# A change to a kernel

A Trainium2 kernel in raw Bass. Each change is traced through the code before it is run; then its result is given, and at the end why.

## The inputs

The reference program's inputs, by name, type and shape:

~~~text
x: float32 [64, 64, 128]
ctx_1024: float32 [64, 64, 128]
mask_Bx1x1xS2_bk0: bool [64, 1, 1, 64]
L0_xattn_Wq: float32 [128, 128]
L0_xattn_bq: float32 [128]
L0_xattn_Wk: float32 [128, 128]
L0_xattn_bk: float32 [128]
L0_xattn_Wv: float32 [128, 128]
L0_xattn_bv: float32 [128]
L0_ffn_Wr: float32 [8, 128]
L0_ffn_Wg: float32 [8, 128, 128]
L0_ffn_Wu: float32 [8, 128, 128]
L0_ffn_Wd: float32 [8, 128, 128]
L0_ffn_Sg: float32 [128, 128]
L0_ffn_Su: float32 [128, 128]
L0_ffn_Sd: float32 [128, 128]
L1_xattn_Wq: float32 [128, 128]
L1_xattn_bq: float32 [128]
L1_xattn_Wk: float32 [128, 128]
L1_xattn_bk: float32 [128]
L1_xattn_Wv: float32 [128, 128]
L1_xattn_bv: float32 [128]
L1_xattn_Wo: float32 [128, 128]
L1_xattn_bo: float32 [128]
L1_xattn_m_k: float32 [1, 64, 128]
L1_xattn_m_v: float32 [1, 64, 128]
L1_ffn_Wqkv: float32 [384, 128]
L1_ffn_bqkv: float32 [384]
L1_ffn_Wo: float32 [128, 128]
L1_ffn_bo: float32 [128]
L1_ffn_g1: float32 [128]
L1_ffn_be1: float32 [128]
L1_ffn_g2: float32 [128]
L1_ffn_be2: float32 [128]
L1_ffn_Wg: float32 [8, 128]
L1_ffn_W1: float32 [8, 128, 512]
L1_ffn_b1: float32 [8, 512]
L1_ffn_W2: float32 [8, 512, 128]
L1_ffn_b2: float32 [8, 128]
~~~

## The kernel

This version passes the check below. Parts that the changes do not touch are left out, as marked.

~~~python
from contextlib import ExitStack
import numpy as np
import concourse.bass as bass
from concourse import mybir
ALU = mybir.AluOpType
ACT = mybir.ActivationFunctionType
AX = mybir.AxisListType
F32 = mybir.dt.float32
BF16 = mybir.dt.bfloat16
U8 = mybir.dt.uint8
P = 128
S = 64
B = 64
N = B * S
T = N // P
GT = 4
GW = GT * P
G = T // GT
EPS = 1e-5
H = 16
DK = P // H
M = 64
# ... lines 23 to 28 stand in the diff
C_BQ, C_BK, C_XBQ, C_XBK, C_MBQ, C_MBK, C_HEAD = range(7)
C_HEAD4 = C_HEAD + 16
NCOLS = C_HEAD4 + 4
def wait(eng, sem, value):
    if isinstance(value, int) and value <= 0:
        return
    eng.wait_ge(sem, value)
def program(nc, x, ctxT, maskrow, wA, wB, wC, memT, mem, wF, w1, w2, b1, b2, rows, cols, out):
    with ExitStack() as ctx:
        def sb(name, shape, dt=F32):
            return ctx.enter_context(nc.sbuf_tensor(name, shape, dt))
        def sem(name):
            return ctx.enter_context(nc.semaphore(name))
        def pair(name):
            return [sem(f"{name}{i}") for i in range(2)]
        bank = ctx.enter_context(nc.psum_tensor("bank", [P, 8, 512], F32))
        X = sb("X", [P, T, P])
        wA_s = sb("wA_s", [P, 3, P])
        rows_s = sb("rows_s", [P, NROWS, P])
        cols_s = sb("cols_s", [P, NCOLS])
        ident = sb("ident", [P, P])
        neghalf = sb("neghalf", [P, GT])
        st = sb("st", [P, 2, GT, 6])
        lsum = sb("lsum", [P, 2, GT, 2])
        ldif = sb("ldif", [P, 2, GT])
        mean = sb("mean", [P, 2, GT])
        ve = sb("ve", [P, 2, GT])
        rstd = sb("rstd", [P, 2, GT])
        xn = sb("xn", [P, 2, GT, P])
        xnT = sb("xnT", [P, 2, GW])
        ctxb = sb("ctxb", [P, 2, GW])
        qT = sb("qT", [P, 2, GW])
        kT = sb("kT", [P, 2, GW])
        vS = sb("vS", [P, 2, GT, P])
        mx = sb("mx", [P, 2, GT])
        ss = sb("ss", [P, 2, GT, S])
        pbd = sb("pbd", [P, 2, GT, P])
        pT = sb("pT", [P, 2, GT, P])
        rs = sb("rs", [P, 2, GT])
        ri = sb("ri", [P, 2, GT])
        NE = E + 1
        big = sb("big", [P, E * 4 * P])
# ... lines 71 to 74 left out
        desc = sb("desc", [P, GT, E])
        le = sb("le", [P, 2, GT, E])
        r8 = [sb(f"r8{i}", [P, GT, E]) for i in range(4)]
        r1 = [sb(f"r1{i}", [P, GT]) for i in range(6)]
        comb = sb("comb", [P, 2, GT, E])
        th = sb("th", [P, 2, GW])
        ga = sb("ga", [P, 2, GW])
        hT = sb("hT", [P, 2, GW])
# ... lines 83 to 94 left out
        csub = sb("csub", [P, 2, 4, P])
# ... lines 96 to 102 left out
        x3 = nc.dram_tensor("x3", (N, P), F32, kind="Internal").ap()
        x3_t = x3.rearrange("(t p) d -> p t d", p=P)
        wF_s = sb("wF_s", [P, 4 * P + E])
        at = [0]
        def part(shape):
            n = int(np.prod(shape))
            v = arena[:, at[0]:at[0] + n]
            at[0] += n
            names = "abcd"[:len(shape)]
            return v.rearrange(f"p ({' '.join(names)}) -> p {' '.join(names)}", **dict(zip(names, shape)))
        xg = part([2, GT, P])
        dbq = sb("dbq", [P, 4])
        q4 = part([2, H4, GW])
        v4 = sb("v4", [P, 2, GT, H4 * (D4 + 1)])
        dmx = sb("dmx", [P, 2, 8])
        dsub = part([2, 8, S])
# ... lines 119 to 132 stand in the diff
        id_zero, id_ready, const_ready = sem("id_zero"), sem("id_ready"), sem("const_ready")
# ... lines 134 to 147 stand in the diff
            for part in ahead:
                part(0, 0, 0)
            def call(g, par, half, half1, last=False):
                def nxt(k):
                    if not last:
                        ahead[k](g + 1, 1 - par, half1)
                main(g, par, half, nxt)
            call(0, 0, 0, 0)
            with eng.Fori(0, (G - 2) // 2) as i:
# ... lines 157 to 205 stand in the diff
                i = nc.tensor.transpose(bank[:, 0, t * P:(t + 1) * P], xn[:, par, t, :], ident[:])
            i.then_inc(n["tr"], 1)
        block = ctx.enter_context(nc.Block())
        @block.sync
        def _(sp):
# ... lines 211 to 213 left out
            def a_load(g, par, half):
# ... lines 215 to 217 left out
                sp.dma_start(ctxb[:, par, :], ctxT[:, bass.ds(g * GW, GW)]).then_inc(a["ctx"][par], 16)
            steps(sp, [a_load], lambda g, par, half, nxt: nxt(0))
            sp.dma_start(wB_s[:], wB).then_inc(wB_in, 16)
            sp.dma_start(wC_s[:], wC.rearrange("p (i d) -> p i d", i=4)).then_inc(wC_in, 16)
# ... lines 222 to 227 stand in the diff
                sp.dma_start(ctxb[:, par, :], ctxT[:, bass.ds(g * GW, GW)]).then_inc(c["ctx"][par], 16)
            def c_store(g, par, half, nxt):
                nxt(0)
                sp.wait_ge(c["xo"], g + 1)
# ... lines 232 to 239 stand in the diff
            def rows_of(dram, g, n):
# ... lines 241 to 259 stand in the diff
        @block.gpsimd
        def _(pool):
            nc.gpsimd.memset(ident[:], 0.0).then_inc(id_zero, 1)
            pool.wait_ge(id_zero, 1)
            nc.gpsimd.affine_select(out=ident[:], in_=ident[:], compare_op=ALU.not_equal, fill=1.0, base=0,
                                    pattern=[[-1, P]], channel_multiplier=1).then_inc(id_ready, 1)
            nc.gpsimd.memset(neghalf[:], -0.5).then_inc(const_ready, 1)
            nc.gpsimd.memset(pbd[:], 0.0).then_inc(const_ready, 1)
# ... lines 268 to 273 stand in the diff
            pool.wait_ge(const_ready, 3)
            for n in (a, b, c):
                steps(pool, [lambda g, par, half: pool_rstd(pool, n, g, par)], lambda g, par, half, nxt: nxt(0))
            pool.wait_ge(c["s"], 16 * G)
            nc.gpsimd.memset(dP[:], 0.0).then_inc(d["const"], 1)
# ... lines 279 to 293 stand in the diff
                dve.wait_ge(a["x"][par], 16 * (half + 1))
                layer_norm_rows(dve, a, g, par)
# ... lines 296 to 300 left out
            def a_main(g, par, half, nxt):
                dve.wait_ge(a["s"], g + 1)
                s = bank[:, 4, 0:GT * S].rearrange("p (t k) -> p t k", t=GT)
                nc.vector.tensor_reduce(mx[:, par, :], s, AX.X, ALU.max).then_inc(a["mx"], 1)
                dve.wait_ge(a["mx"], g + 1)
                wait(dve, a["exp"], g - 1)
                nc.vector.tensor_tensor(ss[:, par], s, mx[:, par, :].unsqueeze(2).to_broadcast([P, GT, S]),
# ... lines 308 to 318 stand in the diff
                    i = nc.vector.scalar_tensor_tensor(xt, bank[:, 6, t * P:(t + 1) * P], ri[:, par, t:t + 1], xt,
                                                       ALU.mult, ALU.add)
                i.then_inc(a["xo"], 1)
# ... lines 322 to 326 left out
            def b_logits(g, par, half):
                lg = bank[:, 1, 0:GT * E].rearrange("p (t e) -> p t e", t=GT)
                dve.wait_ge(b["logit"], g + 1)
                nc.vector.tensor_reduce(r1[0][:], lg, AX.X, ALU.max).then_inc(b["lmax"], 1)
# ... lines 331 to 336 left out
                def then(i):
                    step[0] += 1
                    i.then_inc(b["route"], 1)
                    dve.wait_ge(b["route"], ROUTE * g + step[0])
# ... lines 341 to 363 left out
                nc.vector.scalar_tensor_tensor(rest, one2, 0.5, e8, ALU.mult, ALU.mult).then_inc(b["route"], 1)
                dve.wait_ge(b["route"], ROUTE * g + ROUTE)
                nc.vector.tensor_tensor(comb[:, par], rest, spread(r), ALU.mult).then_inc(b["comb"], 1)
# ... lines 367 to 376 left out
                        nc.vector.scalar_tensor_tensor(xt, o, 0.5, xt, ALU.mult, ALU.add).then_inc(b["acc"], 1)
# ... lines 378 to 421 left out
                def part(g, par, half):
                    dve.wait_ge(c["qT"], g + 1)
                    wait(dve, c["s"], 16 * (g - 1))
                    for h in range(8 * k, 8 * k + 8):
                        i = nc.vector.tensor_scalar(qx[:, par, :, h * S:(h + 1) * S],
                                                    qT[:, par, :].rearrange("p (b s) -> p b s", b=NB),
                                                    cols_s[:, C_HEAD + h:C_HEAD + h + 1], None, ALU.mult)
                    if k:
                        i.then_inc(c["qx"], 1)
                return part
            def c_value(k):
                def part(g, par, half):
                    dve.wait_ge(c["v"], 2 * g + k + 1)
                    wait(dve, c["pv"], 16 * (g - 1))
                    nb = NB // 2
                    v = v1[0:S, par, k * nb:(k + 1) * nb, :].rearrange("p b (h d) -> p b h d", h=H)
                    bias = rows_s[0:S, R_XBV, :].rearrange("p (h d) -> p h d", h=H).unsqueeze(1)
                    for n in range(nb):
                        i = nc.vector.tensor_tensor(
                            v[:, n, :, 0:DK], bank[0:S, 0, n * P:(n + 1) * P].rearrange("p (h d) -> p h d", h=H),
                            rows_s[0:S, R_XBV, :].rearrange("p (h d) -> p h d", h=H), ALU.add)
                    i.then_inc(c["vS"], 1)
# ... lines 444 to 468 left out
                    nc.vector.tensor_reduce(cmx[:, j % 2, :], s, AX.X, ALU.max).then_inc(c["mx"], 1)
# ... lines 470 to 497 left out
            def d_value(g, par, half):
                dve.wait_ge(d["v"], g + 1)
                wait(dve, d["pv"], 4 * (g - 1))
                bias = rows_s[:, R_QKVBV, :].rearrange("p (h d) -> p h d", h=H4)
                for t in range(GT):
                    i = nc.vector.tensor_tensor(
# ... lines 504 to 509 stand in the diff
                    dve.wait_ge(d["s"], 2 * g + m + 1)
                    nc.vector.tensor_reduce(dmx[:, m, :], s, AX.X, ALU.max).then_inc(d["mx"], 1)
                    dve.wait_ge(d["mx"], 2 * g + m + 1)
                    wait(dve, d["exp"], 2 * g + m - 1)
# ... lines 514 to 519 stand in the diff
                    nc.vector.reciprocal(drv[:, m].rearrange("p (h t) -> p h t", h=2), o[:, :, :, D4]).then_inc(d["rv"], 1)
                    dve.wait_ge(d["rv"], 2 * g + m + 1)
                    wait(dve, d["otr"], g)
                    for h in range(2):
                        i = nc.vector.tensor_tensor(
                            dOa[:, :, (2 * m + h) * D4:(2 * m + h + 1) * D4], o[:, h, :, 0:D4],
# ... lines 526 to 586 stand in the diff
                act.wait_ge(a["tr"], g + 1)
                wait(act, a["q"], g - 1)
                nc.scalar.copy(xnT[:, par, :], bank[:, 0, :]).then_inc(a["xnT"], 1)
                act.wait_ge(a["k"], g + 1)
                nc.scalar.activation(kT[:, par, :], bank[:, 2, :], ACT.Identity,
                                     bias=cols_s[:, C_BK:C_BK + 1]).then_inc(a["kT"], 1)
            def a_qT(g, par, half):
                act.wait_ge(a["q"], g + 1)
                nc.scalar.activation(qT[:, par, :], bank[:, 1, :], ACT.Identity,
                                     bias=cols_s[:, C_BQ:C_BQ + 1]).then_inc(a["qT"], 1)
# ... lines 597 to 683 left out
            def d_qT(g, par, half):
# ... lines 685 to 688 left out
                                             scale=cols_s[:, C_HEAD4 + h:C_HEAD4 + h + 1])
                i.then_inc(d["qT"], 1)
# ... lines 691 to 696 stand in the diff
                    wait(act, d["ptr"], 4 * (g - 1) + 2 * m + 2)
                    for n in range(2):
                        h = slice(n * S, (n + 1) * S)
# ... lines 700 to 705 stand in the diff
                    wait(act, d["pv"], w - 1)
                    nc.scalar.copy(cPT[:, h % 2, :], bank[:, 6 + h % 2, :]).then_inc(d["pT"], 1)
# ... lines 708 to 711 left out
                nc.scalar.copy(cOT[:], bank[:, 2, :]).then_inc(d["oT"], 1)
                nxt(1)
            nc.scalar.activation(dbq[:], cols_s[:, C_HEAD4:C_HEAD4 + 4], ACT.Copy,
# ... lines 715 to 742 stand in the diff
                pe.wait_ge(a["xn"], g + 1)
                wait(pe, a["xnT"], g)
# ... lines 745 to 798 left out
                def down(u):
                    w, pu = NE * g + u, (par + u) % 2
                    pe.wait_ge(b["h"], w + 1)
                    wait(pe, b["acc"], w - 1)
                    for t in range(GT):
                        i = nc.tensor.matmul(bank[:, 6 + pu, t * P:(t + 1) * P], hT[:, pu, t * P:(t + 1) * P],
                                             wdown[:, u, :], start=True, stop=True)
                    i.then_inc(b["down"], 1)
# ... lines 807 to 839 left out
                def part(g, par, half):
                    pe.wait_ge(c["kT"], g + 1)
                    if k:
                        pe.wait_ge(c["vS"], 2 * g + 1)
                    for n in range(NB // 2):
                        m = (k * NB // 2 + n) * S
                        i = nc.tensor.matmul(bank[0:S, 0, n * P:(n + 1) * P], ctxb[:, par, m:m + S], wC_s[:, 2, :],
                                             start=True, stop=True)
                    i.then_inc(c["v"], 1)
# ... lines 849 to 956 left out
            def d_v(g, par, half):
                pe.wait_ge(d["qT"], g + 1)
                for t in range(GT):
# ... lines 960 to 965 stand in the diff
                for m in range(2):
                    for h in range(2):
                        for t in range(GT):
                            for n in range(2):
                                k = (2 * t + n) * S
                                i = nc.tensor.matmul(
# ... lines 972 to 982 stand in the diff
                                             v4[:, par, t, h * (D4 + 1):(h + 1) * (D4 + 1)], start=True, stop=True)
                    i.then_inc(d["pv"], 1)
# ... lines 985 to 997 left out
                pe.wait_ge(d["on"], 2 * g + 2)
                for t in range(GT):
# ... lines 1000 to 1064 stand in the diff
    a = {k: np.asarray(v) for k, v in inputs.items()}
    cat = lambda parts: np.ascontiguousarray(np.concatenate([p.reshape(P, -1) for p in parts], axis=1))
    bqkv = a["L1_ffn_bqkv"].reshape(3, P)
    arrays = {
# ... lines 1069 to 1075 left out
        "memT": np.ascontiguousarray(a["L1_xattn_m_k"][0].T),
        "mem": np.ascontiguousarray(a["L1_xattn_m_v"][0]),
# ... lines 1078 to 1084 stand in the diff
            a["L1_ffn_be1"], a["L1_ffn_g2"], a["L1_ffn_be2"]]).reshape(1, -1), (P, NROWS * P))),
        "cols": np.ascontiguousarray(np.stack([a["L0_xattn_bq"], a["L0_xattn_bk"], a["L1_xattn_bq"],
# ... lines 1087 to 1099 left out
~~~

## The check

Each version is built for the chip and then run in the instruction-level simulator with its race detector on. The run must end, and the outputs must be finite and agree with the reference within bounds. A version can fail by a data race, a semaphore race, a deadlock, NaN or inf, wrong values, a read of memory that it has not written, or a refusal by the build. The simulator fills memory that was never written with NaN and refuses most reads of bytes that still belong to an earlier tile. The race detector takes semaphore waits and drains, with what follows from them, as order. Queue order serves between TensorE's matmuls and transposes, except in the row-tile case below; on another engine it does not order a compute instruction's write after an earlier compute instruction's read, whatever the distance. It also counts as data races, when nothing orders them, two engines on one PSUM bank and 32-partition quadrant, reads included; two matmuls from different row tiles of one tiling mode into one bank and quadrant; and two Pool instructions in which different Q7 cores both read or both write the same 16 partitions, the cores being counted from each operand's start partition. A wait on an engine's compute instruction covers its earlier compute instructions. Most reads of SBUF or PSUM bytes last written under another tensor's name are refused, padding included.

## Change 1, to the kernel above

~~~diff
--- before.py
+++ after.py
@@ -23,6 +23,7 @@
 VW = DK + 1
 NEG = -1e30
 E = 8
+NT = T + E
 WQ, WK, WV = range(3)
 R_BV, R_XBV, R_XBO, R_QKVBV, R_BO, R_G1, R_BE1, R_G2, R_BE2 = range(9)
 NROWS = 9
@@ -119,14 +120,37 @@
         dP = part([16, P])
         drv = sb("drv", [P, 2, 8])
         dOa = sb("dOa", [P, GT, P])
-        z = sb("z", [P, GT, P])
+        z = ss[:].rearrange("p i t k -> p (i t k)").rearrange("p (t d) -> p t d", t=GT)
         ys = xg
-        mT = sb("mT", [P, GW])
-        b1_s = sb("b1_s", [P, 4 * E])
-        b2_s = sb("b2_s", [P, P])
+        yT = ga[:, 1, :]
+        mall = sb("mall", [P, T, E])
+        xs = nc.dram_tensor("xs", (NT * P, P), F32, kind="Internal").ap()
+        os = nc.dram_tensor("os", (NT * P, P), F32, kind="Internal").ap()
+        b1_s = part([E * 4 * P])
+        b2_s = hT[:].rearrange("p i w -> p (i w)")
+        before = sb("before", [P, P])
+        ones = sb("ones", [P, 2 * P])
+        zero = sb("zero", [P, P])
+        starts_i = sb("starts_i", [P, T], mybir.dt.int32)
+        starts = sb("starts", [P, T])
+        tiles_i = sb("tiles_i", [P, NT], mybir.dt.int32)
+        tiles = sb("tiles", [P, NT])
+        flat = csub[:].rearrange("p i u k -> p (i u k)")
+        cum, cumx, pos = [flat[:, i * E * T:(i + 1) * E * T].rearrange("p (e t) -> p e t", e=E) for i in range(3)]
+        big8 = th[:, 0, 0:NT * E].rearrange("p (j e) -> p j e", e=E)
+        n8 = [sb(f"n8{i}", [P, E]) for i in range(5)]
+        slotf = sb("slotf", [P, T])
+        slot = sb("slot", [P, T], mybir.dt.uint32)
+        tef = sb("tef", [P, NT])
+        te = sb("te", [P, NT], mybir.dt.int32)
+        xe = [xn[:, i, 0, :] for i in range(2)]
+        xeT = [xnT[:, i, 0:P] for i in range(2)]
+        he = [q4[:, i, 0, :] for i in range(2)]
+        heT = [q4[:, i, 1, :] for i in range(2)]
+        oe = [xn[:, i, 1, :] for i in range(2)]
         w1_s = big
         w2_s = part([E * 4 * P])
-        h4 = q4
+        og = big[:].rearrange("p (t d) -> p t d", t=T)
         yo = vS
         xr = pbd
         w_in = sem("w_in")
@@ -134,14 +158,20 @@
         def sems(prefix, names, **more):
             return {n: sem(f"{prefix}_{n}") for n in names.split()} | more
         wB_in, wC_in = sem("wB_in"), sem("wC_in")
-        LN = "bn ln rstd xn tr xnT "
-        a = sems("a", LN + "q k v qT kT vS s mx sub exp sum ri ptr pT o xo", x=pair("a_x"), ctx=pair("a_ctx"))
-        b = sems("b", LN + "logit lmax lsub lexp route comb gate up tanh act h down acc")
+        stats, scales = sem("stats"), sem("scales")
+        LN = "xn tr xnT "
+        a = sems("a", LN + "q k v qT kT vS s mx sub exp ri ptr pT o xo", ln=stats, rstd=scales, past=0,
+                 x=pair("a_x"), ctx=pair("a_ctx"))
+        b = sems("b", LN + "logit lmax lsub lexp route comb gate up tanh act h down acc", ln=stats, rstd=scales, past=G)
         c = sems("c", LN + "q k v mask qT kT vS s mx sub exp ptr pT pv oc bt rv on otr oT wo xa xo const memrow qx",
-                 ctx=pair("c_ctx"))
-        d = sems("d", LN + "q k v qT kT vS s mx sub exp ptr pT pv rv on otr oT wo z zb lg normed const bq", x=pair("d_x"))
-        dn = sems("dn", LN)
-        e = sems("e", LN + "ys logit route mtr mT bias yb up h down acc lg normed y", out=pair("e_out"), x=pair("e_x"))
+                 ln=stats, rstd=scales, past=2 * G, ctx=pair("c_ctx"))
+        d = sems("d", "ln rstd xnT q k v qT kT vS s mx sub exp ptr pT pv rv on otr oT wo z lg normed const bq ytr yT logit route ycopy",
+                 past=0, x=pair("d_x"))
+        dn = sems("dn", "ln rstd xn tr", past=0)
+        m = sems("m", "tr xT h hb htr hT up o", x=pair("m_x"), out=pair("m_out"))
+        r_step, r_sums, slots_ready = sem("r_step"), sem("r_sums"), sem("slots_ready")
+        xs_zero, xs_in, io_ready = sem("xs_zero"), sem("xs_in"), sem("io_ready")
+        e = sems("e", "add lg normed y", ln=stats, rstd=scales, past=3 * G, x=pair("e_x"), out=pair("e_out"), rows=pair("e_rows"))
         x3_out, wF_in = sem("x3_out"), sem("wF_in")
         x_t = x.rearrange("(t p) d -> p t d", p=P)
         def steps(eng, ahead, main):
@@ -157,49 +187,51 @@
                 call(2 * i + 1, 1, i, i + 1)
                 call(2 * i + 2, 0, i + 1, i + 1)
             call(G - 1, 1, (G - 1) // 2, None, last=True)
-        def layer_norm_stats(dve, done, g, par):
+        def tile_steps(eng, step):
+            for j in range(2):
+                step(j, j, 0, NT - j)
+            with eng.Fori(1, NT // 2 - 1) as i:
+                for j in range(2):
+                    step(2 * i + j, j, i, 3)
+            for j in range(NT - 2, NT):
+                step(j, j % 2, j // 2, NT - j)
+        def layer_norm_stats(dve, n, g, par, src):
+            def then(i, k):
+                i.then_inc(n["ln"], 1)
+                dve.wait_ge(n["ln"], 5 * (g + n["past"]) + k)
+            for t in range(GT):
+                i = nc.vector.bn_stats(st[:, par, t, :], src(t))
+            then(i, 1)
             even, odd = st[:, par, :, 1:3], st[:, par, :, 4:6]
             nc.vector.tensor_tensor(lsum[:, par], even, odd, ALU.add)
-            nc.vector.tensor_tensor(ldif[:, par], even[:, :, 0], odd[:, :, 0], ALU.subtract).then_inc(done, 1)
-            dve.wait_ge(done, 4 * g + 1)
+            then(nc.vector.tensor_tensor(ldif[:, par], even[:, :, 0], odd[:, :, 0], ALU.subtract), 2)
             nc.vector.tensor_scalar(mean[:, par], lsum[:, par, :, 0], 0.5, None, ALU.mult)
-            nc.vector.tensor_tensor(ldif[:, par], ldif[:, par], ldif[:, par], ALU.mult).then_inc(done, 1)
-            dve.wait_ge(done, 4 * g + 2)
-            nc.vector.scalar_tensor_tensor(ve[:, par], ldif[:, par], P / 4.0, lsum[:, par, :, 1],
-                                           ALU.mult, ALU.add).then_inc(done, 1)
-            dve.wait_ge(done, 4 * g + 3)
-            nc.vector.tensor_scalar(ve[:, par], ve[:, par], 1.0 / P, EPS, ALU.mult, ALU.add).then_inc(done, 1)
+            then(nc.vector.tensor_tensor(ldif[:, par], ldif[:, par], ldif[:, par], ALU.mult), 3)
+            then(nc.vector.scalar_tensor_tensor(ve[:, par], ldif[:, par], P / 4.0, lsum[:, par, :, 1],
+                                                ALU.mult, ALU.add), 4)
+            nc.vector.tensor_scalar(ve[:, par], ve[:, par], 1.0 / P, EPS, ALU.mult, ALU.add).then_inc(n["ln"], 1)
+            dve.wait_ge(n["rstd"], g + n["past"] + 1)
         def layer_norm_rows(dve, n, g, par, src=lambda g, t: X[:, g * GT + t, :]):
-            for t in range(GT):
-                i = nc.vector.bn_stats(st[:, par, t, :], src(g, t))
-            i.then_inc(n["bn"], 1)
-            dve.wait_ge(n["bn"], g + 1)
-            layer_norm_stats(dve, n["ln"], g, par)
-            dve.wait_ge(n["rstd"], g + 1)
+            layer_norm_stats(dve, n, g, par, lambda t: src(g, t))
             wait(dve, n["tr"], g - 1)
             for t in range(GT):
                 i = nc.vector.tensor_scalar(xn[:, par, t, :], src(g, t), mean[:, par, t:t + 1],
                                             rstd[:, par, t:t + 1], ALU.subtract, ALU.mult)
             i.then_inc(n["xn"], 1)
         def layer_norm_affine(dve, n, g, par, src, out_rows, r_gain, r_bias):
-            for t in range(GT):
-                i = nc.vector.bn_stats(st[:, par, t, :], src(t))
-            i.then_inc(n["bn"], 1)
-            dve.wait_ge(n["bn"], g + 1)
-            layer_norm_stats(dve, n["ln"], g, par)
-            dve.wait_ge(n["rstd"], g + 1)
+            layer_norm_stats(dve, n, g, par, src)
             for t in range(GT):
                 i = nc.vector.tensor_scalar(xn[:, par, t, :], src(t), mean[:, par, t:t + 1],
                                             rstd[:, par, t:t + 1], ALU.subtract, ALU.mult)
-            i.then_inc(n["xn"], 1)
-            dve.wait_ge(n["xn"], g + 1)
+            i.then_inc(n["lg"], 1)
+            dve.wait_ge(n["lg"], 2 * g + 1)
             nc.vector.tensor_tensor(xn[:, par], xn[:, par], rows_s[:, r_gain:r_gain + 1, :].to_broadcast([P, GT, P]),
                                     ALU.mult).then_inc(n["lg"], 1)
-            dve.wait_ge(n["lg"], g + 1)
+            dve.wait_ge(n["lg"], 2 * g + 2)
             nc.vector.tensor_tensor(out_rows, xn[:, par], rows_s[:, r_bias:r_bias + 1, :].to_broadcast([P, GT, P]),
                                     ALU.add).then_inc(n["normed"], 1)
         def pool_rstd(pool, n, g, par):
-            pool.wait_ge(n["ln"], 4 * (g + 1))
+            pool.wait_ge(n["ln"], 5 * (g + n["past"] + 1))
             nc.gpsimd.tensor_tensor(rstd[:, par, :], ve[:, par, :], neghalf[:], ALU.pow).then_inc(n["rstd"], 1)
         def transpose_xn(pe, n, g, par):
             for t in range(GT):
@@ -222,6 +254,9 @@
             sp.dma_start(memT_s[:], memT).then_inc(wC_in, 16)
             sp.dma_start(mem_s[M:P, :], mem).then_inc(wC_in, 16)
             sp.dma_start(maskb[:], bass.AP(maskrow.tensor, 0, [[0, P], [1, N]])).then_inc(wC_in, 16)
+            sp.wait_ge(const_ready, 3)
+            sp.dma_start(xs.rearrange("(j p) d -> p j d", p=P),
+                         zero[:].unsqueeze(1).to_broadcast([P, NT, P])).then_inc(xs_zero, 16)
             sp.wait_ge(a["o"], G)
             def c_load(g, par, half):
                 wait(sp, c["v"], 2 * g - 2)
@@ -232,8 +267,8 @@
                 sp.dma_start(x3_t[:, bass.ds(g * GT, GT), :], X[:, bass.ds(g * GT, GT), :]).then_inc(x3_out, 16)
             steps(sp, [c_load], c_store)
             sp.dma_start(wF_s[:], wF).then_inc(wF_in, 16)
-            sp.dma_start(b1_s[:], b1).then_inc(wF_in, 16)
-            sp.dma_start(b2_s[0:E, :], b2).then_inc(wF_in, 16)
+            sp.dma_start(b1_s, bass.AP(b1.tensor, 0, [[0, P], [1, 4 * E * P]])).then_inc(wF_in, 16)
+            sp.dma_start(b2_s, bass.AP(b2.tensor, 0, [[0, P], [1, E * P]])).then_inc(wF_in, 16)
             sp.dma_start(w1_s[:], w1).then_inc(wF_in, 16)
             sp.dma_start(w2_s[:], w2).then_inc(wF_in, 16)
             sp.wait_ge(x3_out, 16 * G)
@@ -241,19 +276,34 @@
                 return dram.rearrange("(b g t n) d -> n b g t d", b=B, g=G, n=2)[n][:, bass.ds(g, 1)].rearrange(
                     "b g t d -> b (g t) d")
             def d_load(g, par, half):
-                wait(sp, d["z"], g - 1)
+                wait(sp, d["ytr"], g - 1)
+                wait(sp, d["ycopy"], g - 1)
                 for n in range(2):
                     sp.dma_start(xg[n * S:(n + 1) * S, par], rows_of(x3, g, n)).then_inc(d["x"][par], 16)
             steps(sp, [d_load], lambda g, par, half, nxt: nxt(0))
+            def m_load(j, par, half):
+                wait(sp, m["tr"], j - 1)
+                sp.dma_start(xe[par], xs[bass.ds(j * P, P), :]).then_inc(m["x"][par], 16)
+            def m_store(j, par, half):
+                sp.wait_ge(m["o"], j + 1)
+                sp.dma_start(os[bass.ds(j * P, P), :], oe[par]).then_inc(m["out"][par], 16)
+            def m_step(j, par, half, left):
+                if left > 2:
+                    m_load(j + 2, par, half + 1)
+                m_store(j, par, half)
+            sp.wait_ge(xs_in, 16 * T)
+            m_load(0, 0, 0)
+            m_load(1, 1, 0)
+            tile_steps(sp, m_step)
+            def e_load(g, par, half):
+                wait(sp, e["y"], g - 1)
+                for n in range(2):
+                    sp.dma_start(xr[n * S:(n + 1) * S, par], rows_of(x3, g, n)).then_inc(e["x"][par], 16)
             def e_store(g, par, half, nxt):
                 nxt(0)
                 sp.wait_ge(e["y"], g + 1)
                 for n in range(2):
                     sp.dma_start(rows_of(out, g, n), yo[n * S:(n + 1) * S, par]).then_inc(e["out"][par], 16)
-            def e_load(g, par, half):
-                wait(sp, e["y"], g - 1)
-                for n in range(2):
-                    sp.dma_start(xr[n * S:(n + 1) * S, par], rows_of(x3, g, n)).then_inc(e["x"][par], 16)
             steps(sp, [e_load], e_store)
             for par in range(2):
                 sp.wait_ge(e["out"][par], 16 * G)
@@ -268,6 +318,16 @@
             for k in range(E):
                 i = nc.gpsimd.memset(desc[:, :, k:k + 1], float(E - k))
             i.then_inc(const_ready, 1)
+            nc.gpsimd.memset(zero[:], 0.0)
+            nc.gpsimd.memset(ones[:], 1.0).then_inc(io_ready, 1)
+            pool.wait_ge(io_ready, 1)
+            nc.gpsimd.affine_select(out=before[:], in_=ones[:, 0:P], compare_op=ALU.is_gt, fill=0.0, base=0,
+                                    pattern=[[1, P]], channel_multiplier=-1)
+            nc.gpsimd.iota(starts_i[:], pattern=[[P, T]], base=0, channel_multiplier=0)
+            nc.gpsimd.iota(tiles_i[:], pattern=[[1, NT]], base=0, channel_multiplier=0).then_inc(io_ready, 1)
+            pool.wait_ge(io_ready, 2)
+            nc.gpsimd.tensor_copy(starts[:], starts_i[:])
+            nc.gpsimd.tensor_copy(tiles[:], tiles_i[:]).then_inc(io_ready, 1)
             nc.gpsimd.memset(onesb[:], 1.0)
             nc.gpsimd.memset(v1[:], 1.0).then_inc(c["const"], 1)
             nc.gpsimd.memset(v4[:], 1.0).then_inc(d["const"], 1)
@@ -279,15 +339,27 @@
             def d_rstd(g, par, half, nxt):
                 nxt(0)
                 pool_rstd(pool, d, g, par)
+                pool.wait_ge(d["normed"], g + 1)
+                nc.gpsimd.tensor_copy(X[:, bass.ds(g * GT, GT), :], ys[:, par]).then_inc(d["ycopy"], 1)
             steps(pool, [lambda g, par, half: pool_rstd(pool, dn, g, par)], d_rstd)
-            def e_copy(g, par, half):
-                pool.wait_ge(d["normed"], g + 1)
-                wait(pool, e["tr"], g - 1)
-                nc.gpsimd.tensor_copy(ys[:, par], X[:, bass.ds(g * GT, GT), :]).then_inc(e["ys"], 1)
-            def e_rstd(g, par, half, nxt):
-                nxt(0)
-                pool_rstd(pool, e, g, par)
-            steps(pool, [e_copy], e_rstd)
+            pool.wait_ge(slots_ready, 1)
+            pool.wait_ge(xs_zero, 16)
+            pool.wait_ge(d["ycopy"], G)
+            for t in range(T):
+                pool.indirect_dma_start(xs, bass.IndirectOffsetOnAxis(ap=slot[:, t:t + 1], axis=0),
+                                        X[:, t, :], None).then_inc(xs_in, 16)
+            for par in range(2):
+                pool.wait_ge(m["out"][par], 16 * (NT // 2))
+            for g in range(G):
+                if g >= 2:
+                    pool.wait_ge(e["rows"][g % 2], 16 * GT * (g // 2))
+                for t in range(g * GT, (g + 1) * GT):
+                    pool.indirect_dma_start(og[:, t, :], None, os,
+                                            bass.IndirectOffsetOnAxis(ap=slot[:, t:t + 1], axis=0)
+                                            ).then_inc(e["rows"][g % 2], 16)
+                if g:
+                    pool_rstd(pool, e, g - 1, (g - 1) % 2)
+            pool_rstd(pool, e, G - 1, 1)
         @block.vector
         def _(dve):
             def a_norm(g, par, half):
@@ -308,11 +380,11 @@
                                         ALU.subtract).then_inc(a["sub"], 1)
                 nxt(0)
                 dve.wait_ge(a["exp"], g + 1)
-                nc.vector.tensor_reduce(rs[:, par, :], pbd[:, par], AX.X, ALU.add).then_inc(a["sum"], 1)
-                dve.wait_ge(a["sum"], g + 1)
+                nc.vector.tensor_reduce(rs[:, par, :], pbd[:, par], AX.X, ALU.add).then_inc(a["ri"], 1)
+                dve.wait_ge(a["ri"], 2 * g + 1)
                 nc.vector.reciprocal(ri[:, par, :], rs[:, par, :]).then_inc(a["ri"], 1)
                 nxt(1)
-                dve.wait_ge(a["ri"], g + 1)
+                dve.wait_ge(a["ri"], 2 * g + 2)
                 dve.wait_ge(a["o"], g + 1)
                 for t in range(GT):
                     xt = X[:, g * GT + t, :]
@@ -504,6 +576,22 @@
                         v4[:, par, t, :].rearrange("p (h d) -> p h d", h=H4)[:, :, 0:D4],
                         bank[:, 1, t * P:(t + 1) * P].rearrange("p (h d) -> p h d", h=H4), bias, ALU.add)
                 i.then_inc(d["vS"], 1)
+            def d_route(g):
+                lg = bank[:, 3, 0:GT * E].rearrange("p (t e) -> p t e", t=GT)
+                key = r8[0][:]
+                dve.wait_ge(d["logit"], g + 1)
+                nc.vector.tensor_reduce(r1[0][:], lg, AX.X, ALU.max).then_inc(d["route"], 1)
+                dve.wait_ge(d["route"], 5 * g + 1)
+                nc.vector.tensor_tensor(key, lg, r1[0][:].unsqueeze(2).to_broadcast([P, GT, E]),
+                                        ALU.is_equal).then_inc(d["route"], 1)
+                dve.wait_ge(d["route"], 5 * g + 2)
+                nc.vector.tensor_tensor(key, key, desc[:], ALU.mult).then_inc(d["route"], 1)
+                dve.wait_ge(d["route"], 5 * g + 3)
+                nc.vector.tensor_reduce(r1[1][:], key, AX.X, ALU.max).then_inc(d["route"], 1)
+                dve.wait_ge(d["route"], 5 * g + 4)
+                nc.vector.tensor_tensor(mall[:, bass.ds(g * GT, GT), :], key,
+                                        r1[1][:].unsqueeze(2).to_broadcast([P, GT, E]),
+                                        ALU.is_equal).then_inc(d["route"], 1)
             def d_main(g, par, half, nxt):
                 for m in range(2):
                     s = bank[:, 4 + m, :].rearrange("p (u k) -> p u k", k=S)
@@ -514,6 +602,8 @@
                     nc.vector.tensor_tensor(dsub[:, m], s, dmx[:, m, :].unsqueeze(2).to_broadcast([P, 8, S]),
                                             ALU.subtract).then_inc(d["sub"], 1)
                 nxt(0)
+                if not (isinstance(g, int) and g == 0):
+                    d_route(g - 1)
                 for m in range(2):
                     o = bank[:, 2 + m, 0:8 * (D4 + 1)].rearrange("p (h t d) -> p h t d", h=2, t=GT)
                     dve.wait_ge(d["pv"], 4 * g + 2 * m + 2)
@@ -526,61 +616,76 @@
                             drv[:, m, h * GT:(h + 1) * GT].unsqueeze(2).to_broadcast([P, GT, D4]), ALU.mult)
                     i.then_inc(d["on"], 1)
                 dve.wait_ge(d["wo"], g + 1)
-                nc.vector.tensor_tensor(z[:], xn[:, par], bank[:, 3, :].rearrange("p (t d) -> p t d", t=GT),
+                nc.vector.tensor_tensor(z, xn[:, par], bank[:, 3, :].rearrange("p (t d) -> p t d", t=GT),
                                         ALU.add).then_inc(d["z"], 1)
-                dve.wait_ge(d["z"], g + 1)
-                nc.vector.tensor_tensor(z[:], z[:], rows_s[:, R_BO:R_BO + 1, :].to_broadcast([P, GT, P]),
-                                        ALU.add).then_inc(d["zb"], 1)
-                dve.wait_ge(d["zb"], g + 1)
-                layer_norm_affine(dve, d, g, par, lambda t: z[:, t, :], X[:, bass.ds(g * GT, GT), :], R_G1, R_BE1)
+                dve.wait_ge(d["z"], 2 * g + 1)
+                nc.vector.tensor_tensor(z, z, rows_s[:, R_BO:R_BO + 1, :].to_broadcast([P, GT, P]),
+                                        ALU.add).then_inc(d["z"], 1)
+                dve.wait_ge(d["z"], 2 * g + 2)
+                layer_norm_affine(dve, d, g, par, lambda t: z[:, t, :], ys[:, par], R_G1, R_BE1)
                 nxt(1)
             steps(dve, [d_norm, d_value], d_main)
-            def e_logits(g, par, half):
-                lg = bank[:, 1, 0:GT * E].rearrange("p (t e) -> p t e", t=GT)
-                key = r8[0][:]
-                dve.wait_ge(e["logit"], g + 1)
-                wait(dve, e["acc"], E * (g - 1))
-                nc.vector.tensor_reduce(r1[0][:], lg, AX.X, ALU.max).then_inc(e["route"], 1)
-                dve.wait_ge(e["route"], 5 * g + 1)
-                nc.vector.tensor_tensor(key, lg, r1[0][:].unsqueeze(2).to_broadcast([P, GT, E]),
-                                        ALU.is_equal).then_inc(e["route"], 1)
-                dve.wait_ge(e["route"], 5 * g + 2)
-                nc.vector.tensor_tensor(key, key, desc[:], ALU.mult).then_inc(e["route"], 1)
-                dve.wait_ge(e["route"], 5 * g + 3)
-                nc.vector.tensor_reduce(r1[1][:], key, AX.X, ALU.max).then_inc(e["route"], 1)
-                dve.wait_ge(e["route"], 5 * g + 4)
-                nc.vector.tensor_tensor(le[:, par], key, r1[1][:].unsqueeze(2).to_broadcast([P, GT, E]),
-                                        ALU.is_equal).then_inc(e["route"], 1)
-            def e_bias(g, par, half):
-                y = X[:, bass.ds(g * GT, GT), :]
-                dve.wait_ge(e["bias"], g + 1)
-                dve.wait_ge(e["ys"], g + 1)
-                nc.vector.tensor_tensor(y, y, bank[:, 7, :].rearrange("p (t d) -> p t d", t=GT),
-                                        ALU.add).then_inc(e["yb"], 1)
+            d_route(G - 1)
+            count = [0]
+            def then(i):
+                count[0] += 1
+                i.then_inc(r_step, 1)
+                dve.wait_ge(r_step, count[0])
+            rank = bank[:, 0, 0:E * T].rearrange("p (e t) -> p e t", e=E)
+            total = bank[:, 1, 0:E * T]
+            has = mall[:].rearrange("p t e -> p e t")
+            n_e, used, upto, adjust, n_tmp = [v[:] for v in n8]
+            dve.wait_ge(r_sums, 2)
+            dve.wait_ge(io_ready, 3)
+            then(nc.vector.tensor_tensor_scan(cum[:].rearrange("p e t -> p (e t)"), ones[:, 0:E * T], total, 0.0,
+                                              ALU.mult, ALU.add))
+            then(nc.vector.tensor_tensor(cumx[:], cum[:], total.rearrange("p (e t) -> p e t", e=E), ALU.subtract))
+            then(nc.vector.tensor_tensor(n_e, cum[:, :, T - 1], cumx[:, :, 0], ALU.subtract))
+            then(nc.vector.tensor_tensor(pos[:], n_e.unsqueeze(2).to_broadcast([P, E, T]),
+                                         starts[:].unsqueeze(1).to_broadcast([P, E, T]), ALU.is_gt))
+            then(nc.vector.tensor_reduce(used, pos[:], AX.X, ALU.add))
+            then(nc.vector.tensor_tensor_scan(upto, ones[:, 0:E], used, 0.0, ALU.mult, ALU.add))
+            then(nc.vector.tensor_tensor(n_tmp, upto, used, ALU.subtract))
+            nc.vector.tensor_tensor(big8[:], upto.unsqueeze(1).to_broadcast([P, NT, E]),
+                                    tiles[:].unsqueeze(2).to_broadcast([P, NT, E]), ALU.is_le)
+            then(nc.vector.scalar_tensor_tensor(adjust, n_tmp, float(P), cumx[:, :, 0], ALU.mult, ALU.subtract))
+            nc.vector.tensor_reduce(tef[:], big8[:], AX.X, ALU.add)
+            then(nc.vector.tensor_tensor(pos[:], rank, cumx[:], ALU.add))
+            then(nc.vector.tensor_tensor(pos[:], pos[:], adjust.unsqueeze(2).to_broadcast([P, E, T]), ALU.add))
+            nc.vector.tensor_scalar(te[:], tef[:], float(E - 1), None, ALU.min)
+            then(nc.vector.tensor_tensor(pos[:], pos[:], has, ALU.mult))
+            then(nc.vector.tensor_reduce(slotf[:], pos[:].rearrange("p e t -> p t e"), AX.X, ALU.add))
+            nc.vector.tensor_copy(slot[:], slotf[:]).then_inc(slots_ready, 1)
+            dve.wait_ge(slots_ready, 1)
+            def m_hidden(j, par):
+                expert = dve.value_load(te[0:1, bass.ds(j, 1)], min_val=0, max_val=E - 1)
+                dve.wait_ge(m["h"], j + 1)
+                wait(dve, m["htr"], j - 1)
+                nc.vector.tensor_tensor(he[par], bank[:, 1 + par, :], b1_s[:, bass.ds(expert * 4 * P, 4 * P)],
+                                        ALU.add).then_inc(m["hb"], 1)
+            def m_output(j, par, half):
+                expert = dve.value_load(te[0:1, bass.ds(j, 1)], min_val=0, max_val=E - 1)
+                dve.wait_ge(m["up"], j + 1)
+                wait(dve, m["out"][par], 16 * half)
+                nc.vector.tensor_tensor(oe[par], bank[:, 5 + par, 0:P], b2_s[:, bass.ds(expert * P, P)],
+                                        ALU.add).then_inc(m["o"], 1)
+            def m_step(j, par, half, left):
+                if left > 1:
+                    m_hidden(j + 1, 1 - par)
+                m_output(j, par, half)
+            m_hidden(0, 0)
+            tile_steps(dve, m_step)
             def e_main(g, par, half, nxt):
-                for u in range(E):
-                    w = E * g + u
-                    if u == 0:
-                        dve.wait_ge(e["yb"], g + 1)
-                    dve.wait_ge(e["down"], w + 1)
-                    wait(dve, e["acc"], w)
-                    for t in range(GT):
-                        xt = X[:, g * GT + t, :]
-                        i = nc.vector.scalar_tensor_tensor(z[:, t, :] if u == E - 1 else xt,
-                                                           bank[:, 4 + u % 2, t * P:(t + 1) * P],
-                                                           le[:, par, t, u:u + 1], xt, ALU.mult, ALU.add)
-                    i.then_inc(e["acc"], 1)
-                    if u == 2:
-                        nxt(0)
-                    if u == 3:
-                        nxt(1)
-                dve.wait_ge(e["acc"], E * g + E)
-                wait(dve, e["out"][par], 32 * half)
+                dve.wait_ge(e["rows"][par], 16 * GT * (half + 1))
+                nc.vector.tensor_tensor(z, og[:, bass.ds(g * GT, GT), :], X[:, bass.ds(g * GT, GT), :],
+                                        ALU.add).then_inc(e["add"], 1)
+                dve.wait_ge(e["add"], g + 1)
                 layer_norm_affine(dve, e, g, par, lambda t: z[:, t, :], xn[:, par], R_G2, R_BE2)
                 dve.wait_ge(e["normed"], g + 1)
                 dve.wait_ge(e["x"][par], 32 * (half + 1))
+                wait(dve, e["out"][par], 32 * half)
                 nc.vector.tensor_tensor(yo[:, par], xn[:, par], xr[:, par], ALU.add).then_inc(e["y"], 1)
-            steps(dve, [e_logits, e_bias], e_main)
+            steps(dve, [], e_main)
         @block.scalar
         def _(act):
             def a_xT(g, par, half):
@@ -691,6 +796,10 @@
                 act.wait_ge(d["k"], g + 1)
                 nc.scalar.activation(kT[:, par, :], bank[:, 0, :], ACT.Identity,
                                      bias=cols_s[:, C_MBK:C_MBK + 1]).then_inc(d["kT"], 1)
+            def d_yT(g):
+                act.wait_ge(d["ytr"], g + 1)
+                wait(act, d["logit"], g)
+                nc.scalar.copy(yT, bank[:, 3, :]).then_inc(d["yT"], 1)
             def d_main(g, par, half, nxt):
                 for m in range(2):
                     act.wait_ge(d["sub"], 2 * g + m + 1)
@@ -700,6 +809,8 @@
                         i = nc.scalar.activation(dP[h, 8 * m:8 * m + 8, n * S:(n + 1) * S], dsub[h, m], ACT.Exp,
                                                  scale=D4 ** -0.5)
                     i.then_inc(d["exp"], 1)
+                if not (isinstance(g, int) and g == 0):
+                    d_yT(g - 1)
                 for h in range(H4):
                     w = 4 * g + h
                     act.wait_ge(d["ptr"], w + 1)
@@ -715,28 +826,20 @@
                                  scale=cols_s[:, C_MBQ:C_MBQ + 1]).then_inc(d["bq"], 1)
             act.wait_ge(d["bq"], 1)
             steps(act, [d_xT, d_qT], d_main)
-            def e_xT(g, par, half):
-                act.wait_ge(e["tr"], g + 1)
-                wait(act, e["up"], 4 * E * (g - 1))
-                nc.scalar.copy(xnT[:, par, :], bank[:, 0, :]).then_inc(e["xnT"], 1)
-            def e_mT(g, par, half):
-                act.wait_ge(e["mtr"], g + 1)
-                wait(act, e["bias"], g)
-                nc.scalar.copy(mT[0:E, :], bank[0:E, 0, :]).then_inc(e["mT"], 1)
-            def e_main(g, par, half, nxt):
-                for u in range(E):
-                    for k in range(4):
-                        w = 4 * (E * g + u) + k
-                        act.wait_ge(e["up"], w + 1)
-                        if k == 0:
-                            wait(act, e["down"], E * g + u - 1)
-                        nc.scalar.activation(h4[:, u % 2, k, :], bank[:, 2 + k % 2, :], ACT.Relu,
-                                             bias=b1_s[:, 4 * u + k:4 * u + k + 1]).then_inc(e["h"], 1)
-                    if u == 1:
-                        nxt(0)
-                    if u == 3:
-                        nxt(1)
-            steps(act, [e_xT, e_mT], e_main)
+            d_yT(G - 1)
+            def m_xT(j, par):
+                act.wait_ge(m["tr"], j + 1)
+                wait(act, m["h"], j - 1)
+                nc.scalar.copy(xeT[par], bank[:, 0, 0:P]).then_inc(m["xT"], 1)
+            def m_step(j, par, half, left):
+                act.wait_ge(m["htr"], j + 1)
+                wait(act, m["up"], j - 1)
+                nc.scalar.activation(heT[par], bank[:, 3 + par, :], ACT.Relu).then_inc(m["hT"], 1)
+                if left > 2:
+                    m_xT(j + 2, par)
+            m_xT(0, 0)
+            m_xT(1, 1)
+            tile_steps(act, m_step)
         @block.tensor
         def _(pe):
             def a_kv(g, par, half):
@@ -960,6 +1063,16 @@
                     i = nc.tensor.matmul(bank[:, 1, t * P:(t + 1) * P], xnT[:, par, t * P:(t + 1) * P],
                                          wF_s[:, 2 * P:3 * P], start=True, stop=True)
                 i.then_inc(d["v"], 1)
+            def d_router(g, par):
+                pe.wait_ge(d["normed"], g + 1)
+                for t in range(GT):
+                    i = nc.tensor.transpose(bank[:, 3, t * P:(t + 1) * P], ys[:, par, t, :], ident[:])
+                i.then_inc(d["ytr"], 1)
+                pe.wait_ge(d["yT"], g + 1)
+                for t in range(GT):
+                    i = nc.tensor.matmul(bank[:, 3, t * E:(t + 1) * E], yT[:, t * P:(t + 1) * P], wF_s[:, 4 * P:],
+                                         start=True, stop=True)
+                i.then_inc(d["logit"], 1)
             def d_main(g, par, half, nxt):
                 pe.wait_ge(d["kT"], g + 1)
                 wait(pe, d["sub"], 2 * g)
@@ -972,11 +1085,13 @@
                                     bank[n * S:(n + 1) * S, 4 + m, (h * GT + t) * S:(h * GT + t + 1) * S],
                                     q4[:, par, 2 * m + h, k:k + S], kT[:, par, k:k + S], start=True, stop=True)
                     i.then_inc(d["s"], 1)
+                if not (isinstance(g, int) and g == 0):
+                    d_router(g - 1, 1 - par)
                 def pv(h):
                     w = 4 * g + h
                     pe.wait_ge(d["pT"], w + 1)
                     pe.wait_ge(d["vS"], g + 1)
-                    wait(pe, d["z"], g)
+                    wait(pe, d["z"], 2 * g - 1)
                     for t in range(GT):
                         k = (h % 2 * GT + t) * (D4 + 1)
                         i = nc.tensor.matmul(bank[:, 2 + h // 2, k:k + D4 + 1], cPT[:, h % 2, t * P:(t + 1) * P],
@@ -1000,65 +1115,52 @@
                     i = nc.tensor.transpose(bank[:, 2, t * P:(t + 1) * P], dOa[:, t, :], ident[:])
                 i.then_inc(d["otr"], 1)
                 pe.wait_ge(d["oT"], g + 1)
+                wait(pe, d["route"], 5 * g)
                 for t in range(GT):
                     i = nc.tensor.matmul(bank[:, 3, t * P:(t + 1) * P], cOT[:, t * P:(t + 1) * P], wF_s[:, 3 * P:4 * P],
                                          start=True, stop=True)
                 i.then_inc(d["wo"], 1)
                 nxt(1)
             steps(pe, [d_turn, d_v], d_main)
-            pe.wait_ge(d["z"], G)
-            def e_turn(g, par, half):
-                pe.wait_ge(e["ys"], g + 1)
-                wait(pe, e["mT"], g)
-                for t in range(GT):
-                    i = nc.tensor.transpose(bank[:, 0, t * P:(t + 1) * P], ys[:, par, t, :], ident[:])
-                i.then_inc(e["tr"], 1)
-            def e_router(g, par, half):
-                pe.wait_ge(e["xnT"], g + 1)
-                wait(pe, e["route"], 5 * g)
-                for t in range(GT):
-                    i = nc.tensor.matmul(bank[:, 1, t * E:(t + 1) * E], xnT[:, par, t * P:(t + 1) * P],
-                                         wF_s[:, 4 * P:], start=True, stop=True)
-                i.then_inc(e["logit"], 1)
-            def e_bias(g, par, half):
-                pe.wait_ge(e["route"], 5 * (g + 1))
-                for t in range(GT):
-                    i = nc.tensor.transpose(bank[0:E, 0, t * P:(t + 1) * P], le[:, par, t, :], ident[:])
-                i.then_inc(e["mtr"], 1)
-                pe.wait_ge(e["mT"], g + 1)
-                wait(pe, e["yb"], g)
-                for t in range(GT):
-                    i = nc.tensor.matmul(bank[:, 7, t * P:(t + 1) * P], mT[0:E, t * P:(t + 1) * P], b2_s[0:E, :],
-                                         start=True, stop=True)
-                i.then_inc(e["bias"], 1)
-            def e_main(g, par, half, nxt):
-                def down(u):
-                    w = E * g + u
-                    pe.wait_ge(e["h"], 4 * (w + 1))
-                    wait(pe, e["acc"], w - 1)
-                    for t in range(GT):
-                        for k in range(4):
-                            i = nc.tensor.matmul(bank[:, 4 + u % 2, t * P:(t + 1) * P],
-                                                 h4[:, u % 2, k, t * P:(t + 1) * P],
-                                                 w2_s[:, (4 * u + k) * P:(4 * u + k + 1) * P],
-                                                 start=(k == 0), stop=(k == 3))
-                    i.then_inc(e["down"], 1)
-                for u in range(E):
-                    for k in range(4):
-                        w = 4 * (E * g + u) + k
-                        wait(pe, e["h"], w - 1)
-                        nc.tensor.matmul(bank[:, 2 + k % 2, :], w1_s[:, (4 * u + k) * P:(4 * u + k + 1) * P],
-                                         xnT[:, par, :], start=True, stop=True).then_inc(e["up"], 1)
-                    if u:
-                        down(u - 1)
-                    if u == 1:
-                        nxt(0)
-                    if u == 2:
-                        nxt(1)
-                    if u == 3:
-                        nxt(2)
-                down(E - 1)
-            steps(pe, [e_turn, e_router, e_bias], e_main)
+            d_router(G - 1, 1)
+            pe.wait_ge(d["route"], 5 * G)
+            pe.wait_ge(io_ready, 3)
+            has = mall[:].rearrange("p t e -> p e t")
+            for n, w in enumerate((before[:], ones[:, 0:P])):
+                nc.tensor.matmul(bank[:, n, 0:E * T], w, has, start=True, stop=True).then_inc(r_sums, 1)
+            pe.wait_ge(slots_ready, 1)
+            def m_turn(j, par, half):
+                pe.wait_ge(m["x"][par], 16 * (half + 1))
+                wait(pe, m["xT"], j)
+                nc.tensor.transpose(bank[:, 0, 0:P], xe[par], ident[:]).then_inc(m["tr"], 1)
+            def m_up(j, par):
+                expert = pe.value_load(te[0:1, bass.ds(j, 1)], min_val=0, max_val=E - 1)
+                pe.wait_ge(m["xT"], j + 1)
+                wait(pe, m["hb"], j - 1)
+                nc.tensor.matmul(bank[:, 1 + par, :], xeT[par], w1_s[:, bass.ds(expert * 4 * P, 4 * P)],
+                                 start=True, stop=True).then_inc(m["h"], 1)
+            def m_step(j, par, half, left):
+                pe.wait_ge(m["hb"], j + 1)
+                wait(pe, m["hT"], j - 1)
+                for k in range(4):
+                    i = nc.tensor.transpose(bank[:, 3 + par, k * P:(k + 1) * P], he[par][:, k * P:(k + 1) * P],
+                                            ident[:])
+                i.then_inc(m["htr"], 1)
+                if left > 1:
+                    m_up(j + 1, 1 - par)
+                if left > 2:
+                    m_turn(j + 2, par, half + 1)
+                expert = pe.value_load(te[0:1, bass.ds(j, 1)], min_val=0, max_val=E - 1)
+                pe.wait_ge(m["hT"], j + 1)
+                wait(pe, m["o"], j - 1)
+                for k in range(4):
+                    i = nc.tensor.matmul(bank[:, 5 + par, 0:P], heT[par][:, k * P:(k + 1) * P],
+                                         w2_s[:, bass.ds((expert * 4 + k) * P, P)], start=(k == 0), stop=(k == 3))
+                i.then_inc(m["up"], 1)
+            m_turn(0, 0, 0)
+            m_turn(1, 1, 0)
+            m_up(0, 0)
+            tile_steps(pe, m_step)
 def kernel(**inputs):
     import concourse.bacc as bacc
     from concourse.bass_utils import run_bass_kernel_spmd
@@ -1078,7 +1180,7 @@
         "wF": cat([a["L1_ffn_Wqkv"].T, a["L1_ffn_Wo"].T, a["L1_ffn_Wg"].T]),
         "w1": cat([a["L1_ffn_W1"].transpose(1, 0, 2)]),
         "w2": cat([a["L1_ffn_W2"].reshape(E, 4, P, P).transpose(2, 0, 1, 3)]),
-        "b1": np.ascontiguousarray(a["L1_ffn_b1"].reshape(4 * E, P).T),
+        "b1": np.ascontiguousarray(a["L1_ffn_b1"]),
         "b2": np.ascontiguousarray(a["L1_ffn_b2"]),
         "rows": np.ascontiguousarray(np.broadcast_to(np.stack([
             a["L0_xattn_bv"], a["L1_xattn_bv"], a["L1_xattn_bo"], bqkv[2], a["L1_ffn_bo"], a["L1_ffn_g1"],
~~~

### Trace

1. The diff in order.
 - NT = 32+8 = 40.
 - z becomes a view of ss, yT of ga[:,1], b2_s of hT. b1_s moves into the arena. New: xs, os, mall, zero, ones, before, slot, te. cum/cumx/pos view csub, big8 views th, xe/oe view xn, xeT views xnT, he/heT view q4, og views big.
 - Semaphores: a, b, c, e share stats and scales through `past`. New are m, r_step, r_sums, slots_ready, xs_zero, xs_in, io_ready.
 - tile_steps is new, and the layer-norm counts become 5 per group.
 - Sync: zero fill of xs, broadcast b1/b2, new d_load waits, tile loads and stores.
 - Pool: constants, ycopy, scatter, gather.
 - Vector: a["ri"] counts two per group; d_route, slot arithmetic, m and e stages.
 - Scalar: d_yT and the m stage. PE: d_router in bank 3, count matmuls in banks 0/1, m stage in banks 0 to 6.
 - Host: b1 layout.

2. Shared layer-norm counts, G = 8. In a, g = 0 gives ln 1..5, and Pool waits 5(0+0+1) = 5. In b, g = 0 waits 5(0+8)+1 = 41 after a's 40. In e, g = 7 ends at 5·32 = 160. Scales reach 8, 16, 24, 32. DVE waits for rstd before its next stats, so no later increment meets an earlier wait. `ri`: 2g+1, then 2g+2, matches two increments.

3. Views. z: 2·4·64 = 512 = 4·128. b2_s: 1024 = 8·128. og: 32·128 = 4096 = the size of big. csub holds 1024, and 3·256 = 768 are used. Printed arena parts: 1024+4096+1024+2048+4096+4096 = 16384 floats. The arena's allocation is left out, so its fit rests on unseen lines. The printed qx indexing implies [2, 8, 1024] = 16384 floats, which would match if it lies there. Loads into arena, hT and big come after sp's last wait on c["xo"] ≥ 8, past the users in b and c.

4. Is zero written before sp reads it? `sp.wait_ge(const_ready, 3)` is met by neghalf, pbd and desc, while `memset(zero[:])` stands after the third increment. That wait alone does not cover it. However, all eight a_load calls precede it, and ctxb has two slots; its reuse wait is in lines 215 to 217, left out. A wait there on PE work of group 5 or so would reach back through a["xn"] to Pool's rstd, which is issued after the zero memset. The suspicion depends on an unseen line; no finding is taken from it.

5. xg/ys. Load g writes slot g%2, last used by g-2. `wait(sp, d["ytr"], g - 1)` and `wait(sp, d["ycopy"], g - 1)` cover the PE and Pool reads. Load 2 needs ytr 1. PE does router(0) in main(1) before pv, needing normed 1 from DVE main(0). ycopy 1 needs the same. No cycle.

6. Bank 3 in stage d, middle trip g = 3. PE order: scores into banks 4/5, then `d_router(g - 1, 1 - par)`. Its transposes write bank 3 after normed ≥ 3, which covers DVE's read of wo(2). It waits yT ≥ 3, writes the logits into bank 3 columns 0..31, and increments logit to 3. DVE order in main(3): dmx and dsub, nxt(0) = d_norm(4), then d_route(2), which waits logit ≥ 3. It reads bank 3 twice: `tensor_reduce(r1[0][:], lg` and `tensor_tensor(key, lg`, giving route 11 and 12.

7. What holds PE from overwriting bank 3 before those reads? pv(2) writes `bank[:, 2 + h // 2, k:k + D4 + 1]`, bank 3 from column 0, the logits' columns. Its waits for g = 3, h = 2:
 - `d["pT"] ≥ 15`: ACT's copy, from PE's transposes and ACT's exp. On the printed lines, the latest DVE event behind it is sub(3), before d_route(2).
 - `d["vS"] ≥ 4`: d_value(3), called by nxt(1) at the end of DVE main(2), earlier.
 - `wait(pe, d["z"], 2 * g - 1)` = 5: the first z add of group 2, earlier.
 None is at or after route 12.

8. Does another printed wait serve? `wait(pe, d["route"], 5 * g)` = 15 stands before the wo matmuls, after every pv. There `d["on"] ≥ 2g+2` already covers d_route, so this wait comes too late for pv(2). DVE's `d["pv"] ≥ 4g+2m+2` orders DVE after pv for its own o reads, but does not delay pv. A next-group turn would wait dn["xn"] ≥ 5, which d_norm(4) raises before d_route(2). Lines 985 to 997, holding the ptr transposes and the calls of pv, are left out; the needs visible there are exp and pT, both from ACT. So on the printed lines PE's write and DVE's reads are unordered. The Trainium skill's PSUM page says such an overlap on one bank and quadrant is a collision, with wrong data for the reader. This occurs for g = 1 to 7.

9. Slot arithmetic. The scan takes ones from SBUF and total from PSUM, one PSUM input. cum minus total, and rank plus cumx, likewise. te takes tef after a wait. `slots_ready` follows both te and slot. PE's bank 0 turn waits slots_ready, after rank is read.

10. Tile stage. j = 0, 1 are primed; Fori(1, 19) covers 2..37, then 38, 39. Load j+2 waits tr ≥ j+1. bank 1+par is released by hb, 3+par by hT, 5+par by o. oe waits out ≥ 16·half. The last counts are 16·20 = 320 per parity. Pool overwrites big only after these, so the w1 reads are over.

11. Stage e. rows[par] reaches 64 per group and DVE waits 64(half+1). Pool issues gather 0, gather 1, then rstd 0, so stats are served. The out wait precedes yo. No fault appears there.

12. The scan leaves one firm finding: DVE's two logit reads of bank 3 in d_route(g-1) against PE's pv(2) in main(g), first at g = 1. The detector would report it whatever the timing, unless an unseen wait intervenes. The zero fill is a weaker second place, also a race. The forecast is a data race.

Verdict before the run: it fails with a data race (chance of passing: 14 in 100).

### Result

The version failed with a data race.

~~~text
PsumBankConflict: PSUM bank conflict (core 0): PE WRITE(bank) and the earlier DVE READ(bank) both use PSUM bank 3, partitions 0-31, and nothing orders them: the earlier instruction is DVE instruction #1615 and engine PE is only synchronized with DVE instructions through #1613.
Prior Instruction I-2977 : DVE TensorTensor wait:S[d_route]>=R[DVE_tmp_2974] out=[dt.float32@r80_set:[[32, 128], [1, 32]]] in=[dt.float32@bank_set+1536:[[4096, 128], [1, 32]], dt.float32@r10_set:[[4, 128], [1, 4], [0, 8]]] op=AluOpType.is_equal  update:S[d_route]++1
Current Instruction I-7785 :  PE Matmult wait:S[d_z]>=R[PE_tmp_7739] out=[dt.float32@bank_set+1536:[[4096, 128], [1, 33]]] in=[dt.float32@v4_set+594:[[1056, 128], [1, 33]], dt.float32@cPT_set:[[1024, 128], [1, 128]]] start_tensor_calc=True stop_tensor_calc=True tile_size=(128, 128) tile_position=(0, 0) 
~~~

## Trying a fix

Steps 6 to 8 found this fault. PE's Matmult I-7785, out `bank_set+1536`, 33 columns, waiting on `d_z`, is pv(2); DVE #1615, the `is_equal` updating `d_route`, is d_route's second logit read. PE is ordered only through DVE #1613. A repair must put a `d["route"]` wait before pv's bank 3 writes.

~~~diff
--- before.py
+++ after.py
@@ -1093,4 +1093,5 @@
                     pe.wait_ge(d["vS"], g + 1)
                     wait(pe, d["z"], 2 * g - 1)
+                    wait(pe, d["route"], 5 * g)
                     for t in range(GT):
                         k = (h % 2 * GT + t) * (D4 + 1)
~~~

Route 5g is reached after d_route(g-1) ends, so both logit reads precede pv's writes to bank 3. No cycle appears: PE issues d_router(g-1) before pv, and DVE runs d_route(g-1) before its first wait on pv. Later route increments follow the counted ones in DVE's chain of waits. The run stopped inside stage d, so the slot arithmetic, tile stage and gather may still hide a fault; the zero fill rests on an unseen wait. Chance of passing: 66 in 100.

The patched version passed the check.

The run confirms that the pair in bank 3 was the fault and that no deadlock or hidden fault followed; the patched version was not run on a chip. It cures with more order than needed: route 5g also covers three steps after the reads and holds pv(0) and pv(1), which write bank 2, giving up that overlap. "A repair must put" is too strong: logits in another bank would also serve, if the next write there were ordered after the reads; the printed lines of stage d use all eight banks, so no bank is simply free. The wait before wo was redundant before the patch too, since `d["on"]` already covers `d_route` there.

## Why change 1 failed

Deciding rule, from the check and the Trainium skill's PSUM page: two engines on one bank and quadrant must be ordered. Before the change, bank 3 held no logits in stage d, so DVE's last read of that bank before `pv` of the next group was that of the wo result, and `d["z"]` covered it. A chip can be harmed too, by a collision or by overwritten logits that misroute tokens.

The trace in hindsight. The forecast was right. Steps 6 to 8 decided it, with their example g = 3, and their conclusion holds; the reported pair is that one at odd parity, with g held in a register.

Step 8 left the omitted lines 985 to 997 open; the message confirms that no wait there orders the pair. Step 4 rested on omitted lines 215 to 217, and step 3 on the unseen arena allocation. The patched version keeps the zero fill of `xs` as it was, so step 12's weaker second place did not fail in the simulator.

To carry over. When a result delayed to the next group is put in a PSUM bank already in use, find the first later access to that bank by another engine and check that its waits, or waits its engine made before it, reach the last delayed read; a wait that comes only after that access does not help.
